# Streaming the next images into the two-slot SBUF image buffer in four-row chunks, each issued once the old rows are finished, instead of four large loads per image

A Trainium2 kernel in raw Bass, reviewed for correctness before it was run.

## The reference

~~~python
import numpy as np
import jax
import jax.numpy as jnp
def _softmax(x, axis=-1):
    return jax.nn.softmax(x, axis=axis)
def _gelu(x):
    return jax.nn.gelu(x, approximate=True)
def _silu(x):
    return jax.nn.silu(x)
def _sigmoid(x):
    return jax.nn.sigmoid(x)
def _layernorm(x, axis=-1, eps=1e-5):
    m = jnp.mean(x, axis=axis, keepdims=True)
    v = jnp.var(x, axis=axis, keepdims=True)
    return (x - m) / jnp.sqrt(v + eps)
def _scatter_add(tgt, idx, src, axis=0):
    return tgt.at[idx].add(src)
def _segment_sum(src, seg, n):
    return jax.ops.segment_sum(src, seg, n)
kernel_name = 'mk_conv_preact_d1_conv_nhwc128_6d1b78'
def setup_inputs(seed: int = 0):
    np.random.seed(seed)
    _w = jnp.asarray
    def _rec_inputs():
        import jax
        import jax.numpy as jnp
        _gk = jax.random.key(seed)
        x = -0.000125 + 0.9999 * jax.random.normal(jax.random.fold_in(_gk, 1), (16, 64, 256, 128), jnp.float32)
        return x
    x = _rec_inputs()
    def _L0_conv_setup():
        import jax, jax.numpy as jnp
        import numpy as np
        NUM_HEAD = 2
        key = jax.random.key(seed)
        k1, k2, k3 = jax.random.split(key, 3)
        B, G, L, C = (16, 64, 256, 128)
        x = jax.random.normal(k1, (B, G, L, C), dtype=jnp.float32)
        W_qkv = jax.random.normal(k2, (3 * C, C), dtype=jnp.float32) * C ** (-0.5)
        b_qkv = jax.random.normal(k3, (3 * C,), dtype=jnp.float32) * 0.02
        return {'x': x, 'W_qkv': W_qkv, 'b_qkv': b_qkv}
    _L0_conv_all = _L0_conv_setup()
    _L0_conv_in = {k: v for k, v in _L0_conv_all.items() if k in ('W_qkv', 'b_qkv', )}
    del _L0_conv_all
    return {
        "x": x,
        "L0_conv_W_qkv": _L0_conv_in["W_qkv"],
        "L0_conv_b_qkv": _L0_conv_in["b_qkv"],
    }
def reference(x, L0_conv_W_qkv, L0_conv_b_qkv):
    import jax
    import jax.numpy as jnp
    def _L0_conv_ref(x, W_qkv, b_qkv):
        import jax, jax.numpy as jnp
        import numpy as np
        NUM_HEAD = 2
        B, G, L, C = x.shape
        H = NUM_HEAD
        c = C // H
        scale = C ** 0.5
        qkv = jnp.einsum('bglc,dc->bgld', x, W_qkv) + b_qkv
        qkv = qkv.reshape(B, G, L, 3, H, c).transpose(3, 0, 1, 4, 2, 5)
        q, k, v = (qkv[0], qkv[1], qkv[2])
        score = jnp.einsum('bghlc,bghmc->bghlm', q, k) / scale
        score = jax.nn.softmax(score, axis=-1)
        out = jnp.einsum('bghlm,bghmc->bghlc', score, v)
        out = out.transpose(0, 1, 3, 2, 4).reshape(B, G, L, C)
        return out
    def _gn(v, G=32, eps=1e-5):
        B_, H_, W_, C_ = v.shape
        g = v.reshape(B_, H_, W_, G, C_ // G)
        m = jnp.mean(g, axis=(1, 2, 4), keepdims=True)
        s = jnp.var(g, axis=(1, 2, 4), keepdims=True)
        return ((g - m) / jnp.sqrt(s + eps)).reshape(v.shape)
    def _ln_c(v, eps=1e-6):
        m = jnp.mean(v, axis=-1, keepdims=True)
        s = jnp.var(v, axis=-1, keepdims=True)
        return (v - m) / jnp.sqrt(s + eps)
    def _ln_t(v, eps=1e-5):
        m = jnp.mean(v, axis=-1, keepdims=True)
        s = jnp.var(v, axis=-1, keepdims=True)
        return (v - m) / jnp.sqrt(s + eps)
    def _to_tokens(v):
        B_, H_, W_, C_ = v.shape
        return v.reshape(B_, H_ * W_, C_)
    def _from_tokens(t, like):
        return t.reshape(like.shape)
    x = x + _L0_conv_ref(_gn(x), L0_conv_W_qkv, L0_conv_b_qkv)
    return x
_drawn_inputs = setup_inputs
def setup_inputs(seed=0):
    import zlib
    import numpy as np
    out = dict(_drawn_inputs(seed))
    spreads = {}
    factors = {}
    for name, (base, spread) in spreads.items():
        noise = np.random.default_rng([zlib.crc32(name.encode()), seed]).standard_normal(out[name].shape)
        drawn = base * np.exp(spread * noise) if base else spread * noise
        out[name] = jnp.asarray(drawn.astype(out[name].dtype))
    for name, factor in factors.items():
        out[name] = (out[name] * factor).astype(out[name].dtype)
    return out
~~~

## The kernel before

This version passed the check below.

~~~python
import math
from contextlib import ExitStack
import concourse.bass as bass
from concourse import mybir
F32 = mybir.dt.float32
F32R = mybir.dt.float32r
F16 = mybir.dt.float16
I32 = mybir.dt.int32
ALU = mybir.AluOpType
ACT = mybir.ActivationFunctionType
AX = mybir.AxisListType
P = 128
UNROLL = 4
P_SCALE = 2.0 ** 15
V_TOP = 2.0 ** 14
EPS = 1e-5
def groupnorm_attention(nc: bass.Bass, x: bass.AP, w: bass.AP, b: bass.AP, out: bass.AP):
    IMAGES, ROWS, TOK, C = x.shape
    HEADS, GROUPS = 2, 32
    HC = C // HEADS
    GC = C // GROUPS
    J = TOK // P
    BLOCKS = IMAGES * ROWS
    LAST = BLOCKS - 1
    SCALE = 1.0 / math.sqrt(C)
    NORM_COUNT = ROWS * TOK * GC
    HALF_COUNT = ROWS * J * GC // 2
    assert C == P and J == 2 and ROWS * J * GC == 512 and BLOCKS % UNROLL == 0
    FINISH = 12
    STATS_FROM = ROWS - FINISH - GROUPS
    assert STATS_FROM % UNROLL == 0 and FINISH % UNROLL == 0
    X_AHEAD = 2
    MEASURE, LOAD = "measure", "load"
    LOADS = 4
    LB = ROWS // LOADS
    SETTLE = UNROLL
    assert SETTLE + LOADS * UNROLL <= STATS_FROM
    QK, PAIR = HEADS * J * TOK, HEADS * J * J
    x_img = x.rearrange("n r (p j) c -> n p r (j c)", j=J)
    out_rows = out.rearrange("n r (p j) c -> (n r) p (j c)", j=J)
    with ExitStack() as ctx:
        def sb(name, shape, dt=F32):
            return ctx.enter_context(nc.sbuf_tensor(name, shape, dt))
        def bank(name):
            return ctx.enter_context(nc.psum_tensor(name, [P, 512], F32))
        def sem(name):
            return ctx.enter_context(nc.semaphore(name))
        image = sb("image", [P, 2, ROWS, J * C])
        x_ring = sb("x_ring", [P, 4, J * C])
        y_ring = sb("y_ring", [P, 4, J * C])
        xc = sb("xc", [P, 4, TOK])
        qk = sb("qk", [P, 2, 2, TOK])
        prob = sb("prob", [P, 2, QK])
        p_hi = sb("p_hi", [P, 2, QK], F16)
        p_lo = sb("p_lo", [P, 2, QK], F16)
        pt_hi = sb("pt_hi", [P, 4, PAIR, P], F16)
        pt_lo = sb("pt_lo", [P, 4, PAIR, P], F16)
        v_hi = sb("v_hi", [P, 4, J, HEADS, HC + 1], F16)
        v_lo = sb("v_lo", [P, 4, J, HEADS, HC + 1], F16)
        neg_max = sb("neg_max", [P, 2, HEADS, J])
        rsum = sb("rsum", [P, 2, J * HEADS])
        o_norm = sb("o_norm", [P, 2, J * HEADS, HC])
        ident = sb("ident", [P, P])
        w_in = sb("w_in", [P, 3, C])
        b_in = sb("b_in", [P, 3])
        w_t = sb("w_t", [P, 3, C])
        w_norm = sb("w_norm", [P, 2, 3, C])
        bound = sb("bound", [P, 3])
        v_scale = sb("v_scale", [P, 4])
        spread = sb("spread", [P, 2, P])
        vb_row = sb("vb_row", [P, C])
        vb_hi = sb("vb_hi", [P, C], F16)
        vb_split = sb("vb_split", [P, C], F16)
        half_ones = sb("half_ones", [P, P], F16)
        bn = sb("bn", [P, GROUPS, 2, 3])
        first_bn = sb("first_bn", [P, GROUPS, 2 * LOADS, 3])
        first_dev = sb("first_dev", [P, GROUPS, 2 * LOADS])
        st = sb("st", [P, 6, GROUPS])
        dev = sb("dev", [P, GROUPS, 2])
        wide = sb("wide", [P, 2, GROUPS, GC])
        norm = sb("norm", [P, 2, 2])
        mean_of = sb("mean_of", [P, P])
        var_of = sb("var_of", [P, P])
        xt_bank = bank("xt_bank")
        qk_bank = bank("qk_bank")
        v_bank = bank("v_bank")
        s_bank = [[bank(f"s_bank{m}{h}") for h in range(HEADS)] for m in range(2)]
        o_bank = bank("o_bank")
        o_view = o_bank[:, 0:J * HEADS * (HC + 1)].rearrange("p (a c) -> p a c", c=HC + 1)
        first_in = [sem(f"first_in{i}") for i in range(LOADS)]
        loaded = [sem(f"loaded{i}") for i in range(2)]
        ring_in = [sem(f"ring_in{i}") for i in range(2)]
        stored = [sem(f"stored{i}") for i in range(2)]
        hi_in = [sem(f"hi_in{i}") for i in range(2)]
        lo_in = [sem(f"lo_in{i}") for i in range(2)]
        xt_done = sem("xt_done")
        xc_done = sem("xc_done")
        qk_done = sem("qk_done")
        qkc_done = sem("qkc_done")
        v_done = sem("v_done")
        vhi_done = sem("vhi_done")
        vlo_done = sem("vlo_done")
        s_done = sem("s_done")
        max_done = [sem(f"max_done{h}") for h in range(HEADS)]
        exp_done = sem("exp_done")
        phi_done = sem("phi_done")
        plo_done = sem("plo_done")
        pv_done = sem("pv_done")
        rsum_done = sem("rsum_done")
        o_done = sem("o_done")
        y_done = sem("y_done")
        bn_done = sem("bn_done")
        stat_step = sem("stat_step")
        stat_mm = sem("stat_mm")
        w_loaded = sem("w_loaded")
        const_done = sem("const_done")
        setup_dve = sem("setup_dve")
        setup_pe = sem("setup_pe")
        waited = sem("waited")
        STAT_STEPS = 23
        MEANS_READY, SQUARES_READY, RSTD_READY = 1, 7, 21
        STAT_AT = J * HEADS * (HC + 1)
        STAT_MM_AT = (0, 2, 6)
        STAT_OPS_AT = {0: ((1,),), 1: ((2,), (3,), (4,), (5,)), 2: ((6,), (7,)), 3: ((8, 9), (10,), (11,), (12,)),
                       4: ((13,), (14,), (15,), (16,)), 5: ((17,), (18,), (19,), (20,)), 6: ((21,),),
                       7: ((22,), (23,))}
        block = ctx.enter_context(nc.Block())
        def known_below(base, n):
            return isinstance(base, int) and base < n
        def landed(base, v):
            return base * 8 + 16 * (v // 2 + 1)
        def wait_apart(eng, what, count):
            eng.wait_ge(what, count).then_inc(waited, 1)
        def schedule(eng, order, share=None):
            def step(base, first_row, u, par, row=None, what=None):
                def run(lead, stage, *head):
                    v = u + lead
                    if isinstance(base, int) and not 0 <= base + v <= LAST:
                        return
                    if row is None:
                        at = (par, first_row + v)
                    else:
                        at = (par if 0 <= row + lead < ROWS else 1 - par, (row + lead) % ROWS)
                    stage(*head, base, v, at)
                def next_image(place):
                    if what is not None and (place == MEASURE) == (what[0] == MEASURE):
                        share(base, u, par, what, place)
                order(run, next_image)
            def run_image(img, par, first, last):
                g = img * ROWS
                start = SETTLE
                if first:
                    start = 2 * UNROLL
                    for i in range(-2 * UNROLL, start):
                        step(i // UNROLL * UNROLL, i // UNROLL * UNROLL, i % UNROLL, par, None,
                             (LOAD, img + 1, 0) if i == UNROLL else None)
                else:
                    for i in range(SETTLE):
                        step(g + i // UNROLL * UNROLL, 0, i % UNROLL, par, i)
                with eng.Fori(0, (STATS_FROM - start) // UNROLL) as t:
                    for u in range(UNROLL):
                        step(t * UNROLL + g + start, t * UNROLL + start, u, par, None,
                             (LOAD, img + 1, t + (start - SETTLE) // UNROLL) if u == 0 and not last else None)
                with eng.Fori(0, GROUPS // UNROLL) as t:
                    for u in range(UNROLL):
                        step(t * UNROLL + g + STATS_FROM, t * UNROLL + STATS_FROM, u, par, None,
                             None if last else (MEASURE, img + 1, t * UNROLL + u))
                for i in range(FINISH):
                    row = ROWS - FINISH + i
                    step(g + row // UNROLL * UNROLL, 0, row % UNROLL, par, row,
                         None if last else ("finish", img + 1, i))
                if last:
                    for i in range(2 * UNROLL):
                        step(g + ROWS + i // UNROLL * UNROLL, 0, i % UNROLL, par, ROWS + i)
            run_image(0, 0, True, False)
            with eng.Fori(0, IMAGES // 2 - 1) as q:
                for s in range(2):
                    run_image(q * 2 + (1 + s), 1 - s, False, False)
            run_image(IMAGES - 1, (IMAGES - 1) % 2, False, True)
        @block.sync
        def _(sp):
            def refill(base, v, at):
                par, row = at
                if v % 2:
                    return
                k = v % 4 // 2
                if known_below(base, 2 - v):
                    sp.wait_ge(first_in[0], 16)
                if not known_below(base, 4 - v):
                    sp.wait_ge(xt_done, base + (v - 2))
                sp.dma_start(x_ring[:, 2 * k:2 * k + 2, :], image[:, par, bass.ds(row, 2), :]).then_inc(ring_in[k], 16)
            def transpose_high(base, v, at):
                if not known_below(base, 4 - v):
                    wait_apart(sp, pv_done, base + (v - 3))
                wait_apart(sp, phi_done, base + (v + 1))
                sp.dma_start_transpose(pt_hi[:, v % 4, :, :], p_hi[:, v % 2, :]).then_inc(hi_in[v % 2], 16)
            def transpose_low(base, v, at):
                wait_apart(sp, plo_done, base + (v + 1))
                sp.dma_start_transpose(pt_lo[:, v % 4, :, :], p_lo[:, v % 2, :]).then_inc(lo_in[v % 2], 16)
            def store(base, v, at):
                if v % 2:
                    return
                k = v % 4 // 2
                sp.wait_ge(y_done, base + (v + 2))
                sp.dma_start(out_rows[bass.ds(base + v, 2)].rearrange("r p c -> p r c"),
                             y_ring[:, 2 * k:2 * k + 2, :]).then_inc(stored[k], 16)
            sp.dma_start(w_in[:, :, :], w.rearrange("(t d) c -> d t c", d=P)).then_inc(w_loaded, 16)
            for t in range(3):
                sp.dma_start(b_in[:, t:t + 1], b[t * P:(t + 1) * P].rearrange("(d a) -> d a", a=1)).then_inc(w_loaded, 16)
            for part in range(LOADS):
                sp.dma_start(image[:, 0, part * LB:(part + 1) * LB, :],
                             x_img[0, :, part * LB:(part + 1) * LB, :]).then_inc(first_in[part], 16)
            def order(run, next_image):
                run(-2, transpose_low)
                run(+5, refill)
                run(-6, store)
                run(-1, transpose_high)
            schedule(sp, order)
            for k in range(2):
                sp.wait_ge(stored[k], 16 * BLOCKS // 4)
        @block.tensor
        def _(pe):
            def x_transpose(base, v, at):
                m = v % 4
                pe.wait_ge(ring_in[m // 2], base * 4 + 16 * (v // 4 + 1))
                if not known_below(base, 1 - v):
                    pe.wait_ge(xc_done, base + v)
                for j in range(J):
                    mm = pe.transpose(xt_bank[:, j * P:(j + 1) * P], x_ring[:, m, j * C:(j + 1) * C], ident[:, :])
                mm.then_inc(xt_done, 1)
            def project_qk(base, v, at):
                pe.wait_ge(xc_done, base + (v + 1))
                if not known_below(base, 1 - v):
                    pe.wait_ge(qkc_done, base + v)
                for t in range(2):
                    mm = pe.matmul(qk_bank[:, t * TOK:(t + 1) * TOK], w_norm[:, at[0], t, :], xc[:, v % 4, :],
                                   start=True, stop=True)
                mm.then_inc(qk_done, 1)
            def project_v(base, v, at):
                if not known_below(base, 1 - v):
                    pe.wait_ge(vlo_done, base + v)
                pe.matmul(v_bank[:, 0:J * C], half_ones[:, :], vb_split[:, :].unsqueeze(1).broadcast_to([P, J, C]),
                          start=True, stop=False)
                for j in range(J):
                    mm = pe.matmul(v_bank[:, j * C:(j + 1) * C], xc[:, v % 4, j * P:(j + 1) * P],
                                   w_norm[:, at[0], 2, :], start=False, stop=(j == J - 1))
                mm.then_inc(v_done, 1)
            def scores(base, v, at):
                pe.wait_ge(qkc_done, base + (v + 1))
                if not known_below(base, 2 - v):
                    pe.wait_ge(exp_done, base + (v - 1))
                m = v % 2
                for a in range(J):
                    for h in range(HEADS):
                        c = slice(h * HC, (h + 1) * HC)
                        mm = pe.matmul(s_bank[m][h][:, a * TOK:(a + 1) * TOK], qk[c, m, 0, a * P:(a + 1) * P],
                                       qk[c, m, 1, :], start=True, stop=True)
                mm.then_inc(s_done, 1)
            def values(base, v, at):
                pe.wait_ge(hi_in[v % 2], landed(base, v))
                pe.wait_ge(lo_in[v % 2], landed(base, v))
                pe.wait_ge(vlo_done, base + (v + 1))
                if not known_below(base, 1 - v):
                    pe.wait_ge(o_done, base + v)
                m = v % 4
                for h in range(HEADS):
                    for a in range(J):
                        for j in range(J):
                            i = (h * J + a) * J + j
                            for n, (pp, vv) in enumerate(((pt_lo, v_hi), (pt_hi, v_lo), (pt_hi, v_hi))):
                                mm = pe.matmul(o_view[:, a * HEADS + h, :], pp[:, m, i, :], vv[:, m, j, h, :],
                                               start=(j == 0 and n == 0), stop=(j == J - 1 and n == 2))
                mm.then_inc(pv_done, 1)
            def statistics(n, part):
                if part == 0:
                    pe.wait_ge(stat_step, n + MEANS_READY)
                    pe.matmul(o_bank[:, STAT_AT:STAT_AT + GROUPS], mean_of[:, :], st[:, 0, :],
                              start=True, stop=True).then_inc(stat_mm, 1)
                elif part == 1:
                    pe.wait_ge(stat_step, n + SQUARES_READY)
                    pe.matmul(o_bank[:, STAT_AT:STAT_AT + GROUPS], var_of[:, :], st[:, 3, :], start=True, stop=True)
                    pe.transpose(o_bank[:, STAT_AT + GROUPS:STAT_AT + GROUPS + P],
                                 wide[:, 0, :, :].rearrange("p g c -> p (g c)"), ident[:, :]).then_inc(stat_mm, 1)
                else:
                    pe.wait_ge(stat_step, n + RSTD_READY)
                    pe.transpose(o_bank[:, STAT_AT:STAT_AT + P],
                                 wide[:, 1, :, :].rearrange("p g c -> p (g c)"), ident[:, :]).then_inc(stat_mm, 1)
            pe.wait_ge(const_done, 13)
            pe.wait_ge(setup_dve, 5)
            for t in range(3):
                pe.transpose(s_bank[0][0][:, t * P:(t + 1) * P], w_in[:, t, :], ident[:, :])
            for i in range(2):
                mm = pe.transpose(s_bank[0][1][:, i * P:(i + 1) * P], spread[:, i, :], ident[:, :])
            mm.then_inc(setup_pe, 1)
            for part in range(3):
                statistics(0, part)
            pe.wait_ge(stat_step, STAT_STEPS)
            def share(base, u, par, what, place):
                if what[0] == "finish" and what[2] in STAT_MM_AT:
                    pe.wait_ge(o_done, base + (u - 3))
                    statistics(what[1] * STAT_STEPS, STAT_MM_AT.index(what[2]))
            def order(run, next_image):
                run(0, scores)
                run(+1, project_qk)
                run(0, project_v)
                next_image(0)
                run(-3, values)
                run(+3, x_transpose)
            schedule(pe, order, share)
        @block.scalar
        def _(act):
            def x_copy(base, v, at):
                act.wait_ge(xt_done, base + (v + 1))
                if not known_below(base, 4 - v):
                    act.wait_ge(v_done, base + (v - 3))
                act.activation(xc[:, v % 4, :], xt_bank[:, 0:TOK], ACT.Identity,
                               bias=norm[:, at[0], 0:1]).then_inc(xc_done, 1)
            def qk_copy(base, v, at):
                act.wait_ge(qk_done, base + (v + 1))
                if not known_below(base, 2 - v):
                    act.wait_ge(s_done, base + (v - 1))
                for t in range(2):
                    ins = act.activation(qk[:, v % 2, t, :], qk_bank[:, t * TOK:(t + 1) * TOK], ACT.Identity,
                                         bias=b_in[:, t:t + 1])
                ins.then_inc(qkc_done, 1)
            def v_high(base, v, at):
                act.wait_ge(v_done, base + (v + 1))
                if not known_below(base, 4 - v):
                    act.wait_ge(pv_done, base + (v - 3))
                act.activation(v_hi[:, v % 4, :, :, 0:HC],
                               v_bank[:, 0:J * C].rearrange("p (j h c) -> p j h c", j=J, h=HEADS),
                               ACT.Copy).then_inc(vhi_done, 1)
            def exponent(h, base, v, at):
                m = v % 2
                act.wait_ge(max_done[h], base + (v + 1))
                if h == 0 and not known_below(base, 2 - v):
                    act.wait_ge(plo_done, base + (v - 1))
                for a in range(J):
                    c = (h * J + a) * TOK
                    ins = act.activation(prob[:, m, c:c + TOK], s_bank[m][h][:, a * TOK:(a + 1) * TOK], ACT.Exp,
                                         bias=neg_max[:, m, h, a:a + 1])
                if h == HEADS - 1:
                    ins.then_inc(exp_done, 1)
            act.wait_ge(setup_dve, 16)
            def share(base, u, par, what, place):
                if what[0] == LOAD:
                    part = what[2]
                    if not isinstance(what[1], int) or what[1] > 1:
                        act.wait_ge(y_done, (what[1] - 1) * ROWS)
                    rows = bass.ds(part * LB, LB)
                    act.dma_start(image[:, 1 - par, rows, :], x_img[what[1], :, rows, :]).then_inc(loaded[1 - par], 16)
                elif what[0] == "finish" and what[2] == FINISH - X_AHEAD:
                    act.wait_ge(stat_step, (what[1] + 1) * STAT_STEPS)
            def order(run, next_image):
                next_image(0)
                run(-1, exponent, 0)
                run(-1, exponent, 1)
                run(+2, x_copy)
                run(+1, qk_copy)
                run(0, v_high)
            schedule(act, order, share)
        @block.vector
        def _(dve):
            def row_max(h, base, v, at):
                m = v % 2
                dve.wait_ge(s_done, base + (v + 1))
                if not known_below(base, 2 - v):
                    dve.wait_ge(exp_done, base + (v - 1))
                dve.tensor_reduce(neg_max[:, m, h, :], s_bank[m][h][:, :].rearrange("p (a k) -> p a k", a=J),
                                  AX.X, ALU.max, negate=True).then_inc(max_done[h], 1)
            def p_low(base, v, at):
                dve.wait_ge(phi_done, base + (v + 1))
                if not known_below(base, 2 - v):
                    dve.wait_ge(lo_in[v % 2], landed(base, v - 2))
                dve.scalar_tensor_tensor(out=p_lo[:, v % 2, :], in0=prob[:, v % 2, :], scalar=P_SCALE,
                                         in1=p_hi[:, v % 2, :], op0=ALU.mult,
                                         op1=ALU.subtract).then_inc(plo_done, 1)
            def v_low(base, v, at):
                dve.wait_ge(vhi_done, base + (v + 1))
                dve.tensor_tensor(v_lo[:, v % 4, :, :, 0:HC],
                                  v_bank[:, 0:J * C].rearrange("p (j h c) -> p j h c", j=J, h=HEADS),
                                  v_hi[:, v % 4, :, :, 0:HC], ALU.subtract).then_inc(vlo_done, 1)
            def sums(base, v, at):
                dve.wait_ge(pv_done, base + (v + 1))
                dve.reciprocal(rsum[:, v % 2, :], o_view[:, :, HC]).then_inc(rsum_done, 1)
            def divide(base, v, at):
                m = v % 2
                dve.wait_ge(rsum_done, base + (v + 1))
                if not known_below(base, 2 - v):
                    dve.wait_ge(y_done, base + (v - 1))
                dve.scalar_tensor_tensor(out=o_norm[:, m, :, :], in0=o_view[:, :, 0:HC], scalar=v_scale[:, 2:3],
                                         in1=rsum[:, m, :].unsqueeze(2).broadcast_to([P, J * HEADS, HC]),
                                         op0=ALU.mult, op1=ALU.mult).then_inc(o_done, 1)
            def measure(group, par):
                dve.bn_stats(bn[:, bass.ds(group, 1), :, :].rearrange("p g a b -> p (g a b)"),
                             image[:, par, :, :].rearrange("p r (j c) -> p (r j) c", j=J)[:, :, bass.ds(group * GC, GC)]
                             ).then_inc(bn_done, 1)
            def measure_first(part, group):
                ins = dve.bn_stats(first_bn[:, group, 2 * part:2 * part + 2, :].rearrange("p a b -> p (a b)"),
                                   image[:, 0, part * LB:(part + 1) * LB, :].rearrange(
                                       "p r (j c) -> p (r j) c", j=J)[:, :, group * GC:(group + 1) * GC])
                if part == LOADS - 1:
                    ins.then_inc(bn_done, 1)
            def statistics(n, images, par, k, parts, bn, dev):
                if k > 1:
                    dve.wait_ge(stat_step, n + (k - 1))
                if k == 1:
                    dve.wait_ge(bn_done, (images + 1) * GROUPS)
                    ins = dve.tensor_reduce(st[:, 0, :], bn[:, :, :, 1], AX.X, ALU.add)
                elif k == 2:
                    dve.wait_ge(stat_mm, images * 3 + 1)
                    ins = dve.tensor_scalar(st[:, 1, :], o_bank[:, STAT_AT:STAT_AT + GROUPS], 2.0 / parts, None, ALU.mult)
                elif k == 3:
                    ins = dve.tensor_tensor(dev[:, :, :], bn[:, :, :, 1],
                                            st[:, 1, :].unsqueeze(2).broadcast_to([P, GROUPS, parts]), ALU.subtract)
                elif k == 4:
                    ins = dve.tensor_tensor(dev[:, :, :], dev[:, :, :], dev[:, :, :], ALU.mult)
                elif k == 5:
                    ins = dve.scalar_tensor_tensor(out=dev[:, :, :], in0=dev[:, :, :], scalar=HALF_COUNT * 2.0 / parts,
                                                   in1=bn[:, :, :, 2], op0=ALU.mult, op1=ALU.add)
                elif k == 6:
                    ins = dve.tensor_reduce(st[:, 3, :], dev[:, :, :], AX.X, ALU.add)
                elif k == 7:
                    ins = dve.tensor_scalar(wide[:, 0, :, :], st[:, 1, :].unsqueeze(2).broadcast_to([P, GROUPS, GC]),
                                            -1.0, None, ALU.mult)
                elif k == 8:
                    dve.wait_ge(stat_mm, images * 3 + 2)
                    ins = dve.tensor_scalar(st[:, 4, :], o_bank[:, STAT_AT:STAT_AT + GROUPS], EPS, None, ALU.add)
                elif k == 9:
                    ins = dve.tensor_copy(norm[:, par, 0:1], o_bank[:, STAT_AT + GROUPS:STAT_AT + GROUPS + 1])
                elif k == 10:
                    ins = dve.tensor_scalar(st[:, 2, :].bitcast(I32), st[:, 4, :].bitcast(I32), 1, None,
                                            ALU.logical_shift_right)
                elif k == 11:
                    ins = dve.tensor_scalar(st[:, 5, :].bitcast(I32), st[:, 2, :].bitcast(I32), -1.0,
                                            float(0x5F3759DF), ALU.mult, ALU.add)
                elif k in (12, 15, 18):
                    ins = dve.tensor_tensor(st[:, 2, :], st[:, 5, :], st[:, 5, :], ALU.mult)
                elif k in (13, 16, 19):
                    ins = dve.scalar_tensor_tensor(out=st[:, 2, :], in0=st[:, 2, :], scalar=-0.5,
                                                   in1=st[:, 4, :], op0=ALU.mult, op1=ALU.mult)
                elif k in (14, 17, 20):
                    ins = dve.scalar_tensor_tensor(out=st[:, 5, :], in0=st[:, 2, :], scalar=1.5,
                                                   in1=st[:, 5, :], op0=ALU.add, op1=ALU.mult)
                elif k == 21:
                    ins = dve.tensor_copy(wide[:, 1, :, :], st[:, 5, :].unsqueeze(2).broadcast_to([P, GROUPS, GC]))
                elif k == 22:
                    dve.wait_ge(stat_mm, images * 3 + 3)
                    ins = dve.tensor_copy(norm[:, par, 1:2], o_bank[:, STAT_AT:STAT_AT + 1])
                else:
                    assert k == STAT_STEPS
                    ins = dve.tensor_scalar(w_norm[:, par, :, :], w_t[:, :, :], norm[:, par, 1:2], None, ALU.mult)
                ins.then_inc(stat_step, 1)
            n = [0]
            def chain(ins):
                n[0] += 1
                ins.then_inc(setup_dve, 1)
                dve.wait_ge(setup_dve, n[0])
            dve.wait_ge(w_loaded, 64)
            chain(dve.tensor_scalar(w_in[:, 0, :], w_in[:, 0, :], SCALE, None, ALU.mult))
            dve.tensor_reduce(bound[:, 0:1], w_in[:, 2, :], AX.X, ALU.add, apply_absolute_value=True)
            chain(dve.tensor_reduce(bound[:, 1:2], b_in[:, 2:3], AX.X, ALU.add, apply_absolute_value=True))
            chain(dve.tensor_scalar(bound[:, 2:3], bound[:, 0:1], math.sqrt(NORM_COUNT), bound[:, 1:2],
                                    ALU.mult, ALU.add))
            dve.wait_ge(const_done, 4)
            chain(dve.tensor_scalar(spread[:, 0, :], mean_of[:, :], 0.0, bound[:, 2:3], ALU.mult, ALU.add))
            chain(dve.tensor_scalar(spread[:, 1, :], mean_of[:, :], 0.0, b_in[:, 2:3], ALU.mult, ALU.add))
            dve.wait_ge(setup_pe, 1)
            chain(dve.tensor_reduce(v_scale[:, 0:1], s_bank[0][1][:, 0:P], AX.X, ALU.max))
            chain(dve.tensor_scalar(v_scale[:, 0:1], v_scale[:, 0:1], 2.0 ** -60, None, ALU.max))
            chain(dve.tensor_scalar(v_scale[:, 1:2].bitcast(I32), v_scale[:, 0:1].bitcast(I32), 0x7F800000, None,
                                    ALU.bitwise_and))
            chain(dve.tensor_scalar(v_scale[:, 2:3], v_scale[:, 1:2], 1.0 / V_TOP, None, ALU.mult))
            chain(dve.reciprocal(v_scale[:, 3:4], v_scale[:, 2:3]))
            chain(dve.tensor_copy(w_t[:, 0:2, :], s_bank[0][0][:, 0:2 * P].rearrange("p (t c) -> p t c", t=2)))
            chain(dve.tensor_scalar(w_t[:, 2, :], s_bank[0][0][:, 2 * P:3 * P], v_scale[:, 3:4], None, ALU.mult))
            chain(dve.tensor_scalar(vb_row[:, :], s_bank[0][1][:, P:2 * P], v_scale[:, 3:4], None, ALU.mult))
            chain(dve.tensor_copy(vb_hi[:, :], vb_row[:, :]))
            chain(dve.tensor_tensor(vb_split[:, :], vb_row[:, :], vb_hi[:, :], ALU.subtract))
            chain(dve.tensor_scalar(b_in[:, 0:1], b_in[:, 0:1], SCALE, None, ALU.mult))
            chain(dve.tensor_copy(vb_split[0:P // 2, :], vb_hi[0:P // 2, :]))
            assert n[0] == 17
            for part in range(LOADS):
                dve.wait_ge(first_in[part], 16)
                for group in range(GROUPS):
                    measure_first(part, group)
            for k in range(1, STAT_STEPS + 1):
                statistics(0, 0, 0, k, 2 * LOADS, first_bn, first_dev)
            dve.wait_ge(stat_step, STAT_STEPS)
            def share(base, u, par, what, place):
                if what[0] == MEASURE:
                    if u == 0:
                        dve.wait_ge(loaded[1 - par], (what[1] - 1 + par) * (8 * LOADS)
                                    + (1 - par) * (16 * LOADS))
                    measure(what[2], 1 - par)
                elif what[0] == "finish":
                    ops = STAT_OPS_AT.get(what[2], ())
                    if place < len(ops):
                        for k in ops[place]:
                            statistics(what[1] * STAT_STEPS, what[1], 1 - par, k, 2, bn, dev)
                    elif place == 0 and what[2] == FINISH - X_AHEAD:
                        dve.wait_ge(stat_step, (what[1] + 1) * STAT_STEPS)
            def order(run, next_image):
                run(-4, sums)
                next_image(0)
                run(-2, p_low)
                next_image(1)
                next_image(2)
                run(-4, divide)
                run(-1, v_low)
                run(0, row_max, 0)
                run(0, row_max, 1)
                next_image(3)
                next_image(MEASURE)
            schedule(dve, order, share)
        @block.gpsimd
        def _(pool):
            def p_high(base, v, at):
                if not known_below(base, 2 - v):
                    wait_apart(pool, hi_in[v % 2], landed(base, v - 2))
                    wait_apart(pool, plo_done, base + (v - 1))
                wait_apart(pool, exp_done, base + (v + 1))
                pool.tensor_scalar(p_hi[:, v % 2, :], prob[:, v % 2, :], P_SCALE, 1.0, ALU.mult,
                                   ALU.mult).then_inc(phi_done, 1)
            def finish(base, v, at):
                par, row = at
                m = v % 4
                pool.wait_ge(o_done, base + (v + 1))
                if not known_below(base, 4 - v):
                    pool.wait_ge(stored[m // 2], base * 4 + 16 * (v // 4))
                pool.tensor_tensor(y_ring[:, m, :], image[:, par, bass.ds(row, 1), :].rearrange("p a c -> p (a c)"),
                                   o_norm[:, v % 2, :, :].rearrange("p a c -> p (a c)"), ALU.add).then_inc(y_done, 1)
            pool.memset(ident[:, :], 0.0).then_inc(const_done, 1)
            pool.memset(mean_of[:, :], 1.0 / (2 * P)).then_inc(const_done, 1)
            pool.memset(var_of[:, :], 1.0 / NORM_COUNT).then_inc(const_done, 1)
            pool.wait_ge(const_done, 3)
            pool.affine_select(out=ident[:, :], in_=ident[:, :], compare_op=ALU.not_equal, fill=1.0, base=0,
                               pattern=[[-1, P]], channel_multiplier=1).then_inc(const_done, 1)
            for m in range(4):
                pool.memset(v_hi[:, m, :, :, HC:HC + 1], 1.0).then_inc(const_done, 1)
                pool.memset(v_lo[:, m, :, :, HC:HC + 1], 0.0).then_inc(const_done, 1)
            pool.memset(half_ones[:, :], 2.0 / P).then_inc(const_done, 1)
            def order(run, next_image):
                run(-4, finish)
                run(-1, p_high)
            schedule(pool, order)
_INS = ["x", "L0_conv_W_qkv", "L0_conv_b_qkv"]
def kernel(**inputs):
    import numpy as _np
    import concourse.bacc as _bacc
    from concourse import mybir as _mybir
    from concourse.bass_utils import run_bass_kernel_spmd as _run
    nc = _bacc.Bacc("TRN2", target_bir_lowering=False, num_devices=1)
    arrays, args = {}, []
    for name in _INS:
        a = _np.ascontiguousarray(inputs[name])
        arrays[f"in_{name}_dram"] = a
        args.append(nc.dram_tensor(f"in_{name}_dram", a.shape, _mybir.dt.from_np(a.dtype), kind="ExternalInput").ap())
    shape = inputs["x"].shape
    args.append(nc.dram_tensor("out_0_dram", shape, _mybir.dt.float32, kind="ExternalOutput").ap())
    groupnorm_attention(nc, *args)
    r = _run(nc, [arrays], core_ids=[0])
    return r.results[0]["out_0_dram"]
~~~

## The change

The two-slot `image` buffer used to be refilled by four 16-row DMAs, issued only after the slot's old image was completely finished. This version refills a slot four rows at a time, `LAG` = 20 rows behind the attention pipeline, so the load of image `img + 2` starts while image `img` is still being processed. A `bring` hook on the scalar queue waits on `y_done` for the rows it overwrites. The vector engine still waits for the whole image before measuring it. Three images are now peeled off the end of the loop so that no load runs past the last image.

~~~diff
--- before.py
+++ after.py
@@ -29,13 +29,14 @@
     FINISH = 12
     STATS_FROM = ROWS - FINISH - GROUPS
     assert STATS_FROM % UNROLL == 0 and FINISH % UNROLL == 0
     X_AHEAD = 2
-    MEASURE, LOAD = "measure", "load"
+    MEASURE = "measure"
     LOADS = 4
     LB = ROWS // LOADS
     SETTLE = UNROLL
-    assert SETTLE + LOADS * UNROLL <= STATS_FROM
+    LAG = STATS_FROM
+    CHUNKS = ROWS // UNROLL
     QK, PAIR = HEADS * J * TOK, HEADS * J * J
     x_img = x.rearrange("n r (p j) c -> n p r (j c)", j=J)
     out_rows = out.rearrange("n r (p j) c -> (n r) p (j c)", j=J)
     with ExitStack() as ctx:
@@ -130,10 +131,10 @@
         def landed(base, v):
             return base * 8 + 16 * (v // 2 + 1)
         def wait_apart(eng, what, count):
             eng.wait_ge(what, count).then_inc(waited, 1)
-        def schedule(eng, order, share=None):
-            def step(base, first_row, u, par, row=None, what=None):
+        def schedule(eng, order, share=None, bring=None):
+            def step(base, first_row, u, par, row=None, what=None, coming=None):
                 def run(lead, stage, *head):
                     v = u + lead
                     if isinstance(base, int) and not 0 <= base + v <= LAST:
                         return
@@ -144,40 +145,49 @@
                     stage(*head, base, v, at)
                 def next_image(place):
                     if what is not None and (place == MEASURE) == (what[0] == MEASURE):
                         share(base, u, par, what, place)
+                if coming is not None and u == 0 and bring is not None:
+                    bring(base, *coming)
                 order(run, next_image)
             def run_image(img, par, first, last):
+                final = isinstance(img, int) and img + 2 >= IMAGES
                 g = img * ROWS
                 start = SETTLE
                 if first:
                     start = 2 * UNROLL
                     for i in range(-2 * UNROLL, start):
-                        step(i // UNROLL * UNROLL, i // UNROLL * UNROLL, i % UNROLL, par, None,
-                             (LOAD, img + 1, 0) if i == UNROLL else None)
+                        if bring is not None and i >= 0:
+                            for c in range(i, CHUNKS - LAG // UNROLL, start):
+                                bring(None, 1, 1, c * UNROLL)
+                        step(i // UNROLL * UNROLL, i // UNROLL * UNROLL, i % UNROLL, par, None, None,
+                             (1, 1, ROWS - LAG + i) if i >= 0 else None)
                 else:
                     for i in range(SETTLE):
-                        step(g + i // UNROLL * UNROLL, 0, i % UNROLL, par, i)
+                        step(g + i // UNROLL * UNROLL, 0, i % UNROLL, par, i, None,
+                             None if last else (img + 1, 1 - par, ROWS - LAG + i))
                 with eng.Fori(0, (STATS_FROM - start) // UNROLL) as t:
                     for u in range(UNROLL):
-                        step(t * UNROLL + g + start, t * UNROLL + start, u, par, None,
-                             (LOAD, img + 1, t + (start - SETTLE) // UNROLL) if u == 0 and not last else None)
+                        step(t * UNROLL + g + start, t * UNROLL + start, u, par, None, None,
+                             None if last else (img + 1, 1 - par, t * UNROLL + (ROWS - LAG + start), first))
                 with eng.Fori(0, GROUPS // UNROLL) as t:
                     for u in range(UNROLL):
                         step(t * UNROLL + g + STATS_FROM, t * UNROLL + STATS_FROM, u, par, None,
-                             None if last else (MEASURE, img + 1, t * UNROLL + u))
+                             None if last else (MEASURE, img + 1, t * UNROLL + u),
+                             None if final else (img + 2, par, t * UNROLL + (STATS_FROM - LAG)))
                 for i in range(FINISH):
                     row = ROWS - FINISH + i
                     step(g + row // UNROLL * UNROLL, 0, row % UNROLL, par, row,
-                         None if last else ("finish", img + 1, i))
+                         None if last else ("finish", img + 1, i), None if final else (img + 2, par, row - LAG))
                 if last:
                     for i in range(2 * UNROLL):
                         step(g + ROWS + i // UNROLL * UNROLL, 0, i % UNROLL, par, ROWS + i)
             run_image(0, 0, True, False)
-            with eng.Fori(0, IMAGES // 2 - 1) as q:
+            with eng.Fori(0, IMAGES // 2 - 2) as q:
                 for s in range(2):
                     run_image(q * 2 + (1 + s), 1 - s, False, False)
-            run_image(IMAGES - 1, (IMAGES - 1) % 2, False, True)
+            for img in range(IMAGES - 3, IMAGES):
+                run_image(img, img % 2, False, img == IMAGES - 1)
         @block.sync
         def _(sp):
             def refill(base, v, at):
                 par, row = at
@@ -342,24 +352,23 @@
                 if h == HEADS - 1:
                     ins.then_inc(exp_done, 1)
             act.wait_ge(setup_dve, 16)
             def share(base, u, par, what, place):
-                if what[0] == LOAD:
-                    part = what[2]
-                    if not isinstance(what[1], int) or what[1] > 1:
-                        act.wait_ge(y_done, (what[1] - 1) * ROWS)
-                    rows = bass.ds(part * LB, LB)
-                    act.dma_start(image[:, 1 - par, rows, :], x_img[what[1], :, rows, :]).then_inc(loaded[1 - par], 16)
-                elif what[0] == "finish" and what[2] == FINISH - X_AHEAD:
+                if what[0] == "finish" and what[2] == FINISH - X_AHEAD:
                     act.wait_ge(stat_step, (what[1] + 1) * STAT_STEPS)
             def order(run, next_image):
                 next_image(0)
                 run(-1, exponent, 0)
                 run(-1, exponent, 1)
                 run(+2, x_copy)
                 run(+1, qk_copy)
                 run(0, v_high)
-            schedule(act, order, share)
+            def bring(base, img, par, row, free=False):
+                if not (free or base is None or known_below(base, LAG)):
+                    act.wait_ge(y_done, base - (LAG - UNROLL))
+                rows = bass.ds(row, UNROLL)
+                act.dma_start(image[:, par, rows, :], x_img[img, :, rows, :]).then_inc(loaded[par], 16)
+            schedule(act, order, share, bring)
         @block.vector
         def _(dve):
             def row_max(h, base, v, at):
                 m = v % 2
@@ -489,10 +498,10 @@
             dve.wait_ge(stat_step, STAT_STEPS)
             def share(base, u, par, what, place):
                 if what[0] == MEASURE:
                     if u == 0:
-                        dve.wait_ge(loaded[1 - par], (what[1] - 1 + par) * (8 * LOADS)
-                                    + (1 - par) * (16 * LOADS))
+                        dve.wait_ge(loaded[1 - par], (what[1] - 1 + par) * (8 * CHUNKS)
+                                    + (1 - par) * (16 * CHUNKS))
                     measure(what[2], 1 - par)
                 elif what[0] == "finish":
                     ops = STAT_OPS_AT.get(what[2], ())
                     if place < len(ops):
~~~

## The check

The check is the build for the chip, then a run in the instruction-level simulator with its race detector on. The run must end, and the outputs must be finite and agree with the reference within bounds. The ways it can end:

A. it passes
B. a data race: two accesses to the same memory (SBUF, PSUM or DRAM) that nothing orders, a PSUM bank conflict among them
C. a semaphore race: a wait that different increments can meet, or an increment or clear that is not ordered with a wait and can change what the wait sees
D. deadlock or hang: instructions wait on each other for ever, whether the build finds the cycle, the simulator stops, or the run times out
E. NaN or inf turns up in an output or on the way
F. wrong values: finite, but they differ from the reference by more than the check allows
G. a read of memory that was never written or still holds another tile's data, or an access out of bounds
H. the build refuses the kernel: no space, an operand or instruction that the hardware rules do not allow, or a check of the builder such as low-precision accumulation
I. the chip stops the program with an error

## The review, before the run

Constants: `STATS_FROM` = `LAG` = 20, `CHUNKS` = 16, `UNROLL` = 4. Image m lives in slot m%2.

**Overwriting a slot still in use (highest risk).** `bring` waits `y_done >= base - (LAG - UNROLL)`, which is base-16, so blocks up to base-17 are finished.
- Measure loop: base = g+20+4t writes rows 4t..4t+3 of slot `par`. It needs y_done >= g+4t+4, which equals base-16.
- Finish steps (`u == 0` at rows 52, 56, 60): these write rows 32, 36, 40. At row 52 the wait is g+36, which covers rows 32..35.
- Settle: base = g writes row 44 of the previous image's slot. It needs (g-64)+48 = g-16, which matches.
- Main loop: base = g+4+4t writes row 48+4t. It needs g-12+4t, which matches.

**Other readers of those rows.**
- The pool's `finish` increments `y_done` itself.
- The SP `refill` DMA is ordered by `ring_in`, the PE transpose, `pv_done`, `o_done` and then `y_done`.
- `measure` and `measure_first` precede `stat_step`, hence every later `y_done` of that image.
- The earlier load of the same slot is ordered by the DVE wait on `loaded` or `first_in`, through the same chain.

**Coverage.**
- Image 1: the peeled loop gives chunks 0..10 (`range(i, 11, 8)` for i = 0..7). Settle steps i = 0 and 4 give rows 44 and 48, and three trips give 52, 56, 60. That is 16 chunks with no repeats. No wait is needed because slot 1 is fresh; bases 0 and 4 are below `LAG` and the loop passes `free`.
- Later images: 8 + 3 + 1 + 4 = 16 chunks.
- Images run as 0, then 1..12 (six trips of two), then 13, 14, 15. Image 13 starts loading 15. Image 14 is `final` but still brings rows 44..63 of 15. Image 15 brings nothing. The largest symbolic source index is 12+2 = 14.

**`loaded` counts.** Each image adds 16·16 = 256.
- Odd m: the wait is 128(m-1)+256 = 128(m+1), for (m+1)/2 images in that slot.
- Even m: the wait is 128m, for m/2 images.

The Trainium skill's DMA page warns that DMAs sharing a semaphore can satisfy a partial count early. Here the wait asks for the total of everything issued so far on that semaphore. Image m+2 uses it only from step 20 of image m, behind a `y_done` of image m, which follows all eight DVE waits for m. The two slots have separate semaphores.

**Refill reading the next image too early.** Row 0 of image img+1 is fetched at step 59 after `xt_done` >= g+62. PE transposes block g+61 at step 58, after `next_image(0)` has waited for `RSTD_READY`. That follows all measures and so the full load.

**Deadlock.** Act at step b needs `finish` of block b-17, which the pool does at step b-13. That needs Act work only well before b. DVE's measure at g+20 needs chunks issued at Act step g+16, which wait for y_done >= g (pool step g+3). No cycle.

**Build.** `coming` tuples match `bring(base, img, par, row, free)`, and the other engines leave `bring` as None. `LOAD` has no remaining use, while `LOADS` and `LB` still serve image 0. Symbolic rows stay within 0..63. Dynamic image and row slices on the scalar queue existed before. Extra peeled images only make `base` an int, and `known_below` is false there.

**Transposes, PSUM, numerics.** Untouched. The new loads are ordinary DMAs, which the same skill page allows beside a transpose stream.

The place that deserves the least trust is the `y_done` bound in `bring`. It is exact in all four phases.

A 88%, B 4%, C 3%, D 2%, E 0.5%, F 1%, G 0.5%, H 0.7%, I 0.3%

Forecast: A

## The result

The version passed the check. It also gave the right result on a Trainium2 chip.

## Which parts matter

Each of these was run through the same check:

- the change without its part at lines 33 to 33 (from `MEASURE, LOAD = "measure", "load"`) of the kernel before: passed the check
- the change without its part at lines 361 to 494 (from `schedule(act, order, share)`) of the kernel before: deadlocked ("DeadlockException: Deadlock detected! / simulate(): machine quiescent with 15 timeline(s) still parked — deadlock: /   core 0 I-16591: parked on SemWait { wait: SyncWait { sync_type: semaphore, id: 129, ant_name: Some("o_done"), wait_mode: sem_ge_reg, wait_value: None, wait_reg: Some("Pool_tmp_16585") }, receive_overhead_ns: 8 }")

## Why

The version passed the check and gave the right result on a Trainium2 chip. The explanation below comes from the code; the two runs with a part left out bear on only some of it.

**Overwriting rows still in use.** `bring` writes four rows of a slot after `act.wait_ge(y_done, base - (LAG - UNROLL))`, which is base-16.
- In the measure loop, base is g+20+4t and the rows are 4t to 4t+3. The bound is g+4t+4, exactly those four rows finished.
- At the finish steps (rows 52, 56, 60) the rows start at 32, 36, 40. The bounds are g+36, g+40, g+44.
- At the settle step base is g and the row is 44 of the image before. The need is g-64+48 = g-16.
- In the main loop the row is 48+4t, and both need and bound are g-12+4t.

The pool's `finish` is the last reader of a row, and it raises `y_done` itself. The SP refill of the same row comes earlier, through `ring_in`, the PE transpose, `pv_done` and `o_done`. A bound of `base - LAG` would by itself cover none of the four rows being overwritten (not run).

**Image 1 without a wait.** Slot 1 has no old data. Bases 0 and 4 are below `LAG`, the early calls pass `None`, and the loop passes `first` as `free`. Without `free`, the loop's bound would start at 8-16 = -8; how such a wait behaves is not shown (not run).

**Every row once.** Image 1 gets the chunks starting at rows 0 to 48 in the peeled steps, then 52, 56 and 60 in three trips, 16 in all. Later images get 8+3+1+4 = 16.

**The wait before measuring.** Each image after image 0, which is counted on `first_in`, adds 16·16 = 256 to its slot's `loaded`. DVE waits for 128(m+1) when m is odd and 128m when m is even, the total of everything issued on that semaphore so far. Nothing for image m+2 can raise the count early. Its first chunk waits for `y_done` of image m, which lies behind DVE's waits for image m. Keeping `LOADS` instead of `CHUNKS` would ask for a quarter of the total, so rows could be measured before they land (not run alone).

**The end of the run.** The loop covers images 1 to 12, so the largest `img + 2` there is 14. Image 13 begins loading 15, image 14 is `final` but still brings the tail of 15, and image 15 brings nothing. The old trip count would have reached image 14 with a symbolic index and asked for image 16 (not run).

**What the runs say.** Putting `LOAD` back passed; no other line uses it. Leaving out the part from `schedule(act, order, share)` deadlocked. By the code, that version has no `bring`, so nothing raises `loaded`. DVE's wait in image 0 is then for 16·`LOADS` = 64 on `loaded[1]`. It stands at the end of step 20, after that step's `divide` and before the next one. The pool's `pool.wait_ge(o_done, base + (v + 1))` for a later block waits on that next `divide`. The message prints a Pool-register wait on `o_done`, which fits; it does not print DVE's own wait.

The evidence does not settle the exactness of the `y_done` bound, the `free` flag or the loop count one by one. No timing is shown.

## On a chip

This version also gave the right result on a Trainium2 chip, so the main question after a simulator pass is answered for that run. Several DMAs are counted on one semaphore here: the Trainium skill's page "DMA: Bandwidth & Descriptors" says an intermediate count does not tell which bytes have arrived, and each wait on `loaded` asks for the full total. The code and runs shown say nothing of speed on the chip.

## The review in hindsight

The review forecast A and the result is A. The deciding step was working out `base - (LAG - UNROLL)` in all four phases against the rows each chunk overwrites, and finding the bound equal to the need each time.

The second deciding step was the `loaded` count. It set 256 per image against 128(m+1) and 128m, then asked whether image m+2 could raise the count early. It closed that with the `y_done` wait in `bring`.

Its remark that `LOAD` has no remaining use agrees with the run that kept the constant and passed. Its claim that the chunk loads feed DVE's measure wait fits the deadlock of the run without that part. No real flaw shows.

## What to carry to other kernels

When a load is cut into smaller chunks that chase the consumer through a reused buffer, work out for each loop phase which rows a chunk overwrites and which completion count its wait demands. Recompute every wait on the load semaphore from the new number of chunks, and check that no later load on that semaphore can raise the count early. The Trainium skill's DMA page says a partial count does not tell which bytes have landed, so the wait should ask for the whole total. Moving the producer also means checking that some engine still issues it: the run without the new issuing part deadlocked.
